# A change to a kernel

A Trainium2 kernel in raw Bass. Each change is traced through the code before it is run; then its result is given, and at the end why.

## The inputs

The reference program's inputs, by name, type and shape:

~~~text
x: float32 [8, 256, 128]
cond_1024: float32 [8, 128]
mask_Bx1x1xS_ff0: float32 [8, 1, 1, 256]
L0_cond_router_W: float32 [256, 8]
L0_cond_router_bias: float32 [8]
L0_cond_w1: float32 [128, 256]
L0_cond_w3: float32 [128, 256]
L0_cond_w2: float32 [256, 128]
L0_cond_W1e: float32 [8, 128, 128]
L0_cond_W2e: float32 [8, 128, 128]
L1_cond_W_router: float32 [8, 256]
L1_cond_router_bias: float32 [8]
L1_cond_s_w1: float32 [2, 256, 128]
L1_cond_s_w3: float32 [2, 256, 128]
L1_cond_s_w2: float32 [2, 128, 256]
L1_cond_r_w1: float32 [8, 128, 128]
L1_cond_r_w2: float32 [8, 128, 128]
L2_cond_W: float32 [128, 256]
L2_cond_b: float32 [128]
L2_cond_alpha: float32 [128]
L3_cond_c_attn_w: float32 [128, 384]
L3_cond_c_attn_b: float32 [384]
L3_cond_c_proj_w: float32 [128, 128]
L3_cond_c_proj_b: float32 [128]
L3_cond_uk_w: float32 [128, 128]
L3_cond_uk_b: float32 [128]
L3_cond_uv_w: float32 [128, 128]
L3_cond_uv_b: float32 [128]
~~~

## The kernel

This version passes the check below. Parts that the changes do not touch are left out, as marked.

~~~python
from contextlib import ExitStack
import numpy as np
import concourse.bass as bass
from concourse import mybir
F32 = mybir.dt.float32
BF16 = mybir.dt.bfloat16
F16 = mybir.dt.float16
U32 = mybir.dt.uint32
ACT = mybir.ActivationFunctionType
ALU = mybir.AluOpType
AX = mybir.AxisListType
P = 128
B, T, D = 8, 256, 128
E = 8
H, HD = 16, 8
G, J = 4, 4
HP = 32
SHARED = (2, 4)
SHARED_SCALE = (0.5 / 3.0, 0.5 / 8.0)
GATE_SCALE = (1.0 / 3.0, 1.0 / 4.0)
CHUNKS = (32,) * 8
STARTS = tuple(sum(CHUNKS[:i]) for i in range(len(CHUNKS)))
NC = len(CHUNKS)
QT = 64
NT = T // QT
NEG = -1.0e5
SC = float(1.0 / np.sqrt(HD))
EPS = 1e-9
XP = 32
ZR = 64
NHT, NHB, NHG = 4, 8, 4
TAIL = 2
QZ_ACT = ((), (), (), ())
CU = (8, 4, 2, 2)
EAGER = .03
MOST_A = 2
KQ3 = 3
INTO, OUT_OF = .165, .08
DENSE = .62
EARLY = {6: 0, 7: 1}
CAUSAL_PE = (0, 1, 2)
SHIFT = 16.0
ONES = 120
PARTS = (57344.0, 32.0, 1.0 / 64)
ROUND = (1.5 * 2 ** 23, 1.5 * 2 ** 13)
LEAST = 3.7e9
FLOOR = 9.0e5
NPT = 8
HW = HD + 1
ACT_LAST = ("E", "S", "K", "Q", "GT")
ENGINES = ("pe", "act", "dve", "pool")
SLACK = {"pe": .1, "act": .05, "dve": .05, "pool": .1}
WINDOW = {"pe": .88, "act": .45, "dve": .88, "pool": .88}
def columns(*parts):
    at, out = 0, {}
    for *name, width in parts:
        out[name[0] if len(name) == 1 else tuple(name)] = (at, width)
        at += width
    return out, at
SMALL, N_SMALL = columns(("cond", P), ("wrx0", E), ("wrt0", E), ("wrx1", E), ("wrt1", E), ("rb0", E), ("rb1", E),
                         ("alpha", 1), ("b2", 1), ("ident", P), ("iota", E), ("selc", E))
UP, N_UP = columns(("w1", 0, 256), ("w3", 0, 256), ("e1", 0, E * P), ("w1", 1, 512), ("w3", 1, 512), ("e1", 1, E * P))
DOWN, N_DOWN = columns(("w2", 0, 256), ("e2", 0, E * P), ("w2", 1, 512), ("e2", 1, E * P))
PIECES = ((0, 0, 512), (0, 512, 1536), (1, 1536, 2560), (1, 2560, 3584))
WS = 256.0
GS = 256.0
BS = 256.0
REC, N_REC = columns(("wh", P), ("wz", P))
ATT, N_ATT = columns(("wq", P), ("wk", P), ("wv", P), ("wp", P), ("uk", G * P), ("uv", P), ("qb", 1), ("kb", 1),
                     ("ukb", G), ("pb", 1), ("uvb", 1), ("vb", P), ("causal", P), ("hm", J),
                     ("sk", 1), ("mk", 1), ("hmk", G * H))
def keys_of(t, kb):
    return min(P, QT * (t + 1) - P * kb)
def combos(t, a):
    return range(a * CU[t], (a + 1) * CU[t])
def diagonal(key):
    return key[4] == key[1] // 2 and key[1] not in CAUSAL_PE
def freed_by(key):
    if key[0] == "S" and diagonal(key):
        return ("SC", *key[1:]), "dve"
    return key, "act" if key[0] in ACT_LAST else "dve"
def costs(key):
    k, c = key[0], key[1] if len(key) > 1 else 0
    if k == "W":
        a, b = PIECES[key[2]][1:]
        return {"act": (.08 + (b - a) * .00085,), "dve": (.16 + (b - a) * .00104,)}
    if k == "Y":
        n = CHUNKS[c] * B
        return {"pe": (.0017 * n * min(512 // n, SHARED[key[2]] if key[3] == "s" else E),)}
    if k == "A":
        return {"pe": ((.66, .34, .23, .275)[c],), "dve": (.6 if c != 2 else .47,)}
    if k == "S":
        return {"pe": (.43 if key[4] == c // 2 and not diagonal(key) else .22,), "act": (.5,)}
    if k == "SC":
        return {"dve": (.6,)}
    if k == "AV":
        return {"pe": (.446 * (c // 2 + 1) + (INTO if c == 2 else 0),)}
    if k == "QZ" and key[2] in QZ_ACT[c] and key[3]:
        return {"act": (.68, .68)}
    if k == "XS" and c < 2:
        return {}
    return {
        "XS": {"act": (.31,), "dve": (.34,)}, "R": {"pe": (.14,), "dve": (.13,)}, "RT": {"act": (.18, .25)},
        "RS": {"dve": (.42, .42)}, "RD": {"dve": (.16, .35)}, "RC": {"dve": (.42, .13)}, "RG": {"pool": (.25,) * 6},
        "GT": {"pe": (.13,), "act": (.27,)}, "SA": {"pe": (.655,), "act": (.5,), "dve": (.61,)},
        "SB": {"pe": (.655,), "dve": (.61,)}, "E": {"pe": (.655,), "act": (.5,)}, "M": {"pe": (.22,), "dve": (.6,)},
        "YE": {"dve": (.36,)}, "YH": {"act": (.31,)}, "YL": {"dve": (.34,)}, "Z": {"act": (.38, .38)}, "C": {"pe": (.655,)},
        "IK": {"pe": (.6,), "dve": (.18, .18, .18, .5, .5, .5, .5, .6, .15)}, "VD": {"dve": (.25, 1.15)},
        "VI": {"pe": (.7,), "dve": (.75,)}, "MB": {"dve": (.14,) * 8}, "X3": {"dve": (.55,)},
        "KP": {"pe": (.86,), "act": (.59,), "dve": (.66,)}, "QP": {"pe": (.86,), "act": (.59,), "dve": (.66,)},
        "K": {"pe": (.43,), "act": (.49,)}, "Q": {"pe": (.43,), "act": (.49,)}, "QZ": {"dve": (.27, .27)},
        "V": {"pe": (.44,), "dve": (.56, .56)}, "L": {"dve": (.15,)}, "MT": {"pe": (.25,), "act": (.17,), "dve": (.4,)},
        "EI": {"act": (.2,)}, "AC": {"act": (.5,)}, "X": {"pe": (.84,), "dve": (.23, .24)},
        "TR": {"pe": (.22,), "dve": (.33,)}, "O": {"pe": (.86,), "dve": (.66,)},
        "STEP": {"pe": (.22,)}, "GATE": {"act": (.18,)}, "SCAN": {"dve": (.2,)}, "NEW": {"act": (.18,)}, "DECAY": {"pool": (.25,)},
    }[k]
def tiling(key):
    k = key[0]
    if k == "S":
        return (P, P) if keys_of(key[1], key[4]) == P else (P, QT)
    if k == "AV":
        return (P if key[1] else QT), HP
    return (P, HP) if k in ("MT", "GT", "VI") else (P, QT) if k == "V" else (P, P)
def landed(key):
    if key[0] == "W":
        return (7.2, 7.7, 9.0, 10.0)[key[2]]
    if key[0] == "Y" and key[1] == 0:
        return (9.0, 14.0)[key[2]]
    return {"XS": 15.0, "IK": 25.0, "MB": 12.0}.get(key[0], 7.0)
def schedule(units):
    chain = [(kind, t) for t in range(T) for kind in ("DECAY", "STEP", "GATE", "SCAN", "NEW")]
    needs, banked, number, queues = {}, set(), {}, {}
    for n, (key, bank, need) in enumerate(units):
# ... lines 134 to 136 left out
    for key in chain:
        kind, t = key
# ... lines 139 to 142 left out
            "DECAY": before_t, "STEP": [(("C", c), "pe")] + before_t, "GATE": [(("STEP", t), "pe")],
            "SCAN": [(("GATE", t), "act"), (("DECAY", t), "pool"), (("Z", c), "act")], "NEW": [(("SCAN", t), "dve")]}[kind]]
    for key in chain + [u[0] for u in units]:
        family = (key[:3] if key[0] in ("R", "SA", "SB", "E", "M", "GT") else key if key[0] == "Y" else
                  key[0] if key[0] in ("STEP", "GATE", "SCAN", "NEW", "DECAY") else "P" if key[0] in ("KP", "QP") else
                  key[0] if key[0] in ("S", "SC", "AV") else key[:2])
        for eng, parts in costs(key).items():
# ... lines 150 to 153 left out
    end = {(("XS", 0), "pool"): 7.0, (("XS", 1), "pool"): 11.3}
# ... lines 155 to 158 left out
    lists, nth, bank_of, before = {eng: [] for eng in ENGINES}, {}, {}, {}
    hb_users, hg_users, sa_users, s_users, av_done = [], [], [], [], [0]
    hb_at, hg_at = {}, {}
    open_at = {NHT: ("NEW", T - 1), NHT + 1: ("NEW", T - 1)}
    def bank():
        at = []
        for i, k in enumerate(users):
            first = (open_at[i], "act") if i >= NHT else None
            free_by = freed_by(k) if k else first
            if (first and first not in end) or (free_by and free_by not in end):
                continue
            at.append((max(end[free_by] if free_by else 0.0, end[first] if first else 0.0) + .1, i))
        return min(at) if at else None
    y_of = lambda k: ("Y", k[1], k[2], "e" if k[0] == "M" else "s", k[3])
    def start(key, part, eng):
        kind, at = key[0], max(free[eng], landed(key))
# ... lines 175 to 189 left out
        if eng == "pe":
# ... lines 191 to 199 left out
                if m not in end:
                    return None
                at = max(at, end[m] - .6)
            if kind in ("M", "SB"):
                if len(hg_users) >= NHG and (y_of(hg_users[-NHG]), "pe") not in end:
                    return None
                if key[1] and any((k, "pe") not in end for k in earlier(key)):
                    return None
            if kind == "SA" and sa_users and (("SB",) + sa_users[-1][1:], "pe") not in end:
                return None
# ... lines 210 to 224 left out
        if eng == "dve":
            if kind == "SC" and s_users.index(("S",) + key[1:]) >= NPT:
                av = (("AV",) + s_users[s_users.index(("S",) + key[1:]) - NPT][1:3], "pe")
                if av not in end:
                    return None
                at = max(at, end[av] + .08)
            if kind in ("M", "SB") and hg_at[key] >= NHG:
                at = max(at, end[y_of(hg_users[hg_at[key] - NHG]), "pe"] + .08)
            if kind == "SA" and sa_users.index(key):
                k = (("SB",) + sa_users[sa_users.index(key) - 1][1:], "dve")
                if k not in end:
                    return None
                at = max(at, end[k] + .03)
        return at
    def earlier(key):
        _, c, l, _ = key
        return ([("M", c - 1, l, i) for i in range(E * CHUNKS[c - 1] * B // 512)] +
                [("SB", c - 1, l, i) for i in range(max(1, SHARED[l] * CHUNKS[c - 1] * B // 512))])
    def switch(key):
        of = tiling(key)
        if of == shape[0]:
            return 0.0
        return INTO if of != (P, P) else OUT_OF
    def fits(key, eng, at, cost):
        if number[key] < 0 or at >= soon[eng] or at + cost <= soon[eng] + SLACK[eng]:
            return True
        k, done = last[eng]
        return cost > WINDOW[eng] and k in ("STEP", "NEW", "SCAN") and at <= done + .15
    def foresee(key, at):
        kind, t = key
        gate = at + .43 if kind == "STEP" else at
        scan = gate + .22 if kind in ("STEP", "GATE") else at
        new = scan + .24 if kind != "NEW" else at
        ready = new + .22
        c = chunk_of(t + 1) if t + 1 < T else None
        ready = 1e9 if c is None or (("C", c), "pe") not in end else max(ready, end[("C", c), "pe"])
        if kind == "STEP":
            soon["act"] = gate
        if kind in ("STEP", "GATE"):
            soon["dve"] = scan
        if kind in ("GATE", "SCAN"):
            soon["act"] = new
        if kind != "DECAY":
            soon["pool"] = new + .23
        if kind == "NEW":
            soon["act"] = ready + .43
        if kind in ("SCAN", "NEW"):
            soon["dve"] = ready + .66
        soon["pe"] = ready
    while queues:
        found = []
        for (eng, family), queue in queues.items():
# ... lines 277 to 283 left out
        t0, eng = min(f[:2] for f in found)
        at, _, _, family = min((f for f in found if f[1] == eng and f[0] <= t0 + EAGER), key=lambda f: f[2:3] + f[:1])
        key, part = queues[eng, family].pop(0)
        if not queues[eng, family]:
            del queues[eng, family]
        kind, parts = key[0], costs(key)[eng]
        if eng == "pe":
# ... lines 291 to 293 left out
            if kind == "E":
                hb_at[key] = len(hb_users)
                hb_users.append(key)
            if kind in ("M", "SB"):
                hg_at[key] = len(hg_users)
                hg_users.append(key)
            if kind == "SA":
                sa_users.append(key)
            if kind == "S":
                s_users.append(key)
            if kind == "AV":
                av_done[0] += 2 * (key[1] // 2 + 1)
        free[eng] = at + parts[part]
        if eng == "pe":
            shape[0] = (QT, QT) if kind == "X" else (QT, HP) if key[:2] == ("AV", 2) else tiling(key)
        lists[eng].append((key, part if len(parts) > 1 else None))
# ... lines 310 to 314 left out
            if kind != "DECAY":
                last[eng] = kind, free[eng]
                foresee(key, at)
    return lists, nth, bank_of, before, hg_at, hb_at, end
def warming(order):
    at = [i for i, (key, _) in enumerate(order) if key[0] == "STEP"]
    out = {}
    for i, j in zip(at, at[1:]):
        work = sum(costs(key)["pe"][0] for key, _ in order[i + 1:j] if key[0] != "MT")
        out[order[i][0][1]] = max(0, round((DENSE - work) / .107))
    return out
def plan():
    units = []
    def add(key, bank, *needs):
        units.append((key, bank, needs))
# ... lines 330 to 335 left out
        for kind in "KQ":
# ... lines 337 to 352 left out
    def qz_engine(t, g, i, by):
        return "act" if g in QZ_ACT[t] and i else "dve", by
    def maxima(t, p):
        for b in (2 * p, 2 * p + 1):
            for a in range(H // 2 // CU[t]):
                gs = sorted({c // 2 for c in combos(t, a)})
                add(("A", t, b, a), True,
                    (("MB",), "dma", "pe"), *[(("K", t2, g), "act", "pe") for g in gs for t2 in range(t + 1)],
                    *[(("QZ", t, c // 2, c % 2), *qz_engine(t, c // 2, c % 2, "pe")) for c in combos(t, a)])
        add(("L", t, p), False, (("A", t, 2 * p + 1, H // 2 // CU[t] - 1), "dve", "dve"))
        add(("MT", t, p), True, (("L", t, p), "dve", "pe"),
            *([(("X", t - 2, p), "pe", "act")] if t >= 2 else []))
        add(("EI", t, p), False, (("MT", t, p), "dve", "act"),
            (("E", NC - 1, 1, E * CHUNKS[-1] * B // 512 - 1), "act", "act"))
# ... lines 367 to 394 left out
    for c in range(NC):
        n = CHUNKS[c] * B
        k = n // P
        for l in range(2):
# ... lines 399 to 417 left out
            add(("RG", c, l), False, (("RC", c, l), "dve", "pool"),
                *([(("GT", c - 1, l), "pe", "pool")] if c else []))
            add(("GT", c, l), True, (("RG", c, l), "pool", "pe"),
                *([(("M", c - 1, l, E * CHUNKS[c - 1] * B // 512 - 1), "pe", "pe")] if c else []))
            f = 512 // n
            fs = min(f, SHARED[l])
            wide = 60 + fs * n * .84, 100 + fs * n * 1.05
# ... lines 425 to 429 left out
            for i in range(E // f):
                add(("E", c, l, i), True, *x, *we)
            for i in range(E // f):
                add(("M", c, l, i), True, (("E", c, l, i), "act", "dve"), (("GT", c, l), "act", "pe"))
                add(("Y", c, l, "e", i), False, (("M", c, l, i), "dve", "pe"),
                    *([(("YE", c - 1, l), "dve", "pe")] if c else []))
            last = [("Y", c, l, "e", i) for i in range(E // f)] + [("Y", c, l, "s", i) for i in range(SHARED[l] // fs)]
# ... lines 437 to 440 left out
        end = STARTS[c] + CHUNKS[c]
# ... lines 442 to 467 left out
def x_users(c, l):
    if c < 0:
        return []
    n = CHUNKS[c] * B
    f = 512 // n
    return ([("R", c, l, r) for r in range((n // P + 1) // 2)] + [("E", c, l, i) for i in range(E // f)] +
            [(s, c, l, i) for s in ("SA", "SB") for i in range(SHARED[l] // min(f, SHARED[l]))])
def chunk_of(t):
    return max(i for i in range(NC) if STARTS[i] <= t)
def build(nc, x_in, small_in, up_in, down_in, rec_in, att_in, maskr_in, out):
    lists, nth, bank_of, before, hg_of, hb_of, _ = plan()
    with ExitStack() as ctx:
        def sb(name, shape, dt=F32):
            return ctx.enter_context(nc.sbuf_tensor(name, shape, dt))
        def ps(name):
            return ctx.enter_context(nc.psum_tensor(name, [P, 512], F32))
        def sem(name):
            return ctx.enter_context(nc.semaphore(name))
# ... lines 486 to 492 left out
        rec = sb("rec", [P, N_REC])
        att = sb("att", [P, N_ATT])
        ident = sb("ident", [P, P], BF16)
        sel = sb("sel", [P, E, P], F16)
        tc = sb("tc", [P, 2, E])
        lg = sb("lg", [P, 2, 4, E])
        th = sb("th", [P, 2, 4, E])
# ... lines 500 to 504 left out
        pick = sb("pick", [P, 2, 4, E])
        both = sb("both", [P, 2, 4, 2, E])
        both_s = sb("both_s", [P, 2, 4, 2, E])
        den2 = sb("den2", [P, 2, 4])
        rcp2 = sb("rcp2", [P, 2, 4])
        zer2 = sb("zer2", [P, 2, 4])
        gr = sb("gr", [P, 4, E])
        g2 = sb("g2", [P, 2, 4, 2 * E], F16)
        gt = sb("gt", [P, 2, 512], F16)
        id16 = sb("id16", [P, P], F16)
        hb = sb("hb", [P, NHB, 512])
        hg = sb("hg", [P, NHG, 512])
        silu = sb("silu", [P, 2, 512])
        sth, sgl = silu[:, 0], silu[:, 1]
# ... lines 519 to 550 left out
        twice = sb("twice", [P, 2, P], BF16)
        jmask = sb("jmask", [P, 2])
        pt = hb[:, 0:NPT, :]
        avs = hg[:, 2:4, :]
        vimgd = kq[:].rearrange("p a b n -> p (a b n)").bitcast(F32).rearrange("p (b d) -> p b d", b=B)
        on = hg[:, 0:2, :]
        onq = sel[:].rearrange("p e n -> p (e n)").bitcast(F32).rearrange("p (a d) -> p a d", d=P)
        rden = sb("rden", [P, 2, H])
        ob = silu[:].rearrange("p a (b q) -> p a b q", b=B)
        raw = qz[:].rearrange("p a b g j q -> p (a b g j q)").bitcast(F32)
# ... lines 561 to 563 left out
        hid = [ps(f"hid{i}") for i in range(NHT - 1)] + [vbk] + cbk
# ... lines 565 to 571 left out
        pe_done = sem("pe_done")
        act_done = sem("act_done")
        dve_done = sem("dve_done")
        dve_link = sem("dve_link")
        act_link = sem("act_link")
        pool_set = sem("pool_set")
        x_hi = sem("x_hi")
        x_split = sem("x_split")
        gates_made = sem("gates_made")
        pool_link = sem("pool_link")
        consts = sem("consts")
        cond_pe = sem("cond_pe")
        gate_pre = sem("gate_pre")
        gate_th = sem("gate_th")
        decay = sem("decay")
        blend = sem("blend")
# ... lines 588 to 590 left out
        def S(name):
            a, n = SMALL[name]
            return small[:, a:a + n]
        def D(l, name, i):
            a, _ = DOWN[name, l]
            return down[:, a + i * P:a + i * P + P]
        def x_part(c, l, part, cols):
            return xsp1[:, part, cols] if l else xsp0[:, c % 2, part, cols]
        def A(name, i=None, w=P):
            a, n = ATT[name]
            return att[:, a:a + n] if i is None else att[:, a + i * w:a + i * w + w]
# ... lines 602 to 605 left out
        for key, _ in lists["pe"]:
# ... lines 607 to 609 left out
        order_of = lambda kinds, eng: [k for k, part in lists[eng] if k[0] in kinds and part in (None, 0)]
        hg_key = sorted(hg_of, key=hg_of.get)
        hb_key = sorted(hb_of, key=hb_of.get)
        kq_key, s_key, sa_key = order_of(("KP", "QP"), "act"), order_of(("S",), "pe"), order_of(("SA",), "act")
        kq_order = {k: i for i, k in enumerate(kq_key)}
        s_order = {k: i for i, k in enumerate(s_key)}
        def cols(c):
            return slice(STARTS[c] * B, (STARTS[c] + CHUNKS[c]) * B)
        block = ctx.enter_context(nc.Block())
        @block.sync
        def _(sp):
            sp.dma_start(small[:], small_in).then_inc(in_small, 16)
            d1_at = DOWN["w2", 1][0]
            for i in (0, 1):
                sp.dma_start(raw[:, PIECES[i][1]:PIECES[i][2]], up_in[:, PIECES[i][1]:PIECES[i][2]]).then_inc(in_up[i], 16)
            sp.dma_start(down[:, 0:d1_at], down_in[:, 0:d1_at]).then_inc(in_down[0], 16)
            sp.dma_start(x[:, cols(1)], x_in[:, cols(1)]).then_inc(in_x[1], 16)
            for i in (2, 3):
                sp.dma_start(raw[:, PIECES[i][1]:PIECES[i][2]], up_in[:, PIECES[i][1]:PIECES[i][2]]).then_inc(in_up[i], 16)
            sp.dma_start(down[:, d1_at:], down_in[:, d1_at:]).then_inc(in_down[1], 16)
            for c in range(2, NC):
                sp.dma_start(x[:, cols(c)], x_in[:, cols(c)]).then_inc(in_x[c], 16)
            sp.dma_start(att[:], att_in).then_inc(in_att, 16)
            sp.dma_start(maskr[:], maskr_in[0:1, :].rearrange("o (x q) -> (o x) q", q=QT)).then_inc(in_mask, 16)
            sp.wait_ge(dve_done, nth["dve", ("W", 1, 3)])
            sp.dma_start(qz[ONES + 1:P].rearrange("p a b g j q -> p (a b g j) q"),
                         crow[ONES + 1:P].rearrange("p (o q) -> p o q", o=1).broadcast_to([P - ONES - 1, 2 * B * G * J, QT])
                         ).then_inc(mask_rows, 16)
            for kind, *key in sorted(order_of(("MT", "O", "MB"), "dve"), key=lambda k: nth["dve", k]):
                sp.wait_ge(dve_done, nth["dve", (kind, *key)])
                if kind == "MB":
                    for r in range(8):
                        for g in range(G):
                            sp.dma_start(kp[ONES + r:ONES + r + 1, g].rearrange("o b (x q) -> o (b x) q", q=QT),
                                         mrow[:, r, :]).then_inc(mask_rows, 16)
                elif kind == "MT":
                    t, p = key
                    for i in range(2):
                        sp.dma_start(qz[ONES:ONES + 1, t % 2, 2 * p + i].rearrange("o g j q -> o (g j) q"),
                                     rows[0:H, 4 * (t % 2) + p, i * QT:i * QT + QT]).then_inc(rows_in[t % 2][p], 16)
                else:
                    t, = key
                    sp.dma_start(out[:, :, t * QT:(t + 1) * QT], ob[:, t % 2, :, :]).then_inc(stored[t % 2], 16)
            for o in range(2):
                sp.wait_ge(stored[o], 16 * (NT // 2))
        @block.gpsimd
        def _(pool):
            def split_x(c):
                n = CHUNKS[c] * B
                pool.wait_ge(in_x[c], 16)
                nc.gpsimd.tensor_copy(xsp0[:, c % 2, 0, 0:n], x[:, cols(c)]).then_inc(x_hi, 1)
                pool.wait_ge(x_hi, c + 1)
                nc.gpsimd.tensor_tensor(xsp0[:, c % 2, 1, 0:n], x[:, cols(c)], xsp0[:, c % 2, 0, 0:n],
                                        ALU.subtract).then_inc(x_split, 1)
            nc.gpsimd.memset(dd[:, :, 0, :, 0], 0.0)
            nc.gpsimd.memset(dd[:, :, 0, :, 2], 1.0).then_inc(pool_set, 1)
            nc.gpsimd.memset(gt[:], 0.0).then_inc(pool_set, 1)
            nc.gpsimd.memset(spread[:], 0.0).then_inc(pool_set, 1)
            for c in (0, 1):
                split_x(c)
            nc.gpsimd.memset(vx[:], 1.0).then_inc(pool_set, 1)
            chain = [0]
            def link(ins):
                chain[0] += 1
                ins.then_inc(pool_link, 1)
            tts, tsc = nc.gpsimd.tensor_tensor, nc.gpsimd.tensor_scalar
            for (kind, *key), part in lists["pool"]:
                if kind == "DECAY":
                    t, = key
                    if t:
                        pool.wait_ge(h_full, t)
                    else:
                        pool.wait_ge(in_rec, 32)
                        pool.wait_ge(consts, 1)
                    tts(dd[:, t % ZR, 1, :, 2], hs[:, t, :], leak[:, 0:1].broadcast_to([P, B]), ALU.mult).then_inc(decay, 1)
                else:
                    c, l = key
                    k = CHUNKS[c] * B // P
                    wide = lambda a: a.rearrange("p (k o) -> p k o", o=1).broadcast_to([P, k, E])
                    if part == 0:
                        pool.wait_ge(dve_done, nth["dve", ("RC", c, l)])
                        if c:
                            pool.wait_ge(pe_done, nth["pe", ("GT", c - 1, l)])
                        if nth["pool", ("RG", c, l)] > 1:
                            pool.wait_ge(gates_made, nth["pool", ("RG", c, l)] - 1)
                    else:
                        pool.wait_ge(pool_link, chain[0])
                    if part == 0:
                        link(tts(pick[:, l, 0:k, :], both[:, l, 0:k, 0, :], both[:, l, 0:k, 1, :], ALU.add))
                    elif part == 1:
                        link(tts(gr[:, 0:k, :], sg[:, l, 0:k, :], wide(rcp2[:, l, 0:k]), ALU.mult))
                    elif part == 2:
                        link(tts(gr[:, 0:k, :], gr[:, 0:k, :], wide(zer2[:, l, 0:k]), ALU.add))
                    elif part == 3:
                        link(tts(gr[:, 0:k, :], gr[:, 0:k, :], pick[:, l, 0:k, :], ALU.mult))
                    elif part == 4:
                        link(nc.gpsimd.tensor_copy(g2[:, l, 0:k, 0:E], gr[:, 0:k, :]))
                    else:
                        tts(g2[:, l, 0:k, E:2 * E], gr[:, 0:k, :], g2[:, l, 0:k, 0:E], ALU.subtract).then_inc(gates_made, 1)
        @block.scalar
        def _(act):
            act.dma_start(x[:, cols(0)], x_in[:, cols(0)]).then_inc(in_x[0], 16)
# ... lines 712 to 716 left out
            def unit(key, part):
# ... lines 718 to 743 left out
                elif kind == "RT":
                    _, c, l = key
                    k = CHUNKS[c] * B // P
                    act.wait_ge(dve_done, nth["dve", ("R", c, l, 1 if k > 2 else 0)])
                    if c:
                        act.wait_ge(gates_made, nth["pool", ("RG", c - 1, l)])
                        act.wait_ge(dve_done, nth["dve", ("RS", c - 1, l)])
                    if part == 0:
                        nc.scalar.activation(th[:, l, 0:k, :], lg[:, l, 0:k, :], ACT.Tanh, scale=0.5).then_inc(act_link, 1)
                        chain[0] += 1
                    else:
                        act.wait_ge(act_link, chain[0])
                        nc.scalar.activation(sg[:, l, 0:k, :], th[:, l, 0:k, :], ACT.Copy, scale=0.5, bias=0.5).then_inc(act_done, 1)
                elif kind == "GT":
                    _, c, l = key
                    n = CHUNKS[c] * B
                    if c:
                        act.wait_ge(pe_done, nth["pe", ("M", c - 1, l, E * CHUNKS[c - 1] * B // 512 - 1)])
                    nc.scalar.activation(gt[0:2 * E, l, 0:n], hid[bank_of[key]][0:2 * E, 0:n], ACT.Copy).then_inc(act_done, 1)
                elif kind == "YH":
                    _, c = key
                    n = CHUNKS[c] * B
                    act.wait_ge(dve_done, nth["dve", ("YE", c, 0)])
                    if c:
                        act.wait_ge(pe_done, max(nth["pe", u] for u in x_users(c - 1, 1)))
                    nc.scalar.activation(xsp1[:, 0, 0:n], x[:, cols(c)], ACT.Copy).then_inc(act_done, 1)
                elif kind == "SA":
# ... lines 771 to 857 left out
        def _(pe):
            def free(key):
                k = before[key]
                if bank_of[key] >= NHT:
                    pe.wait_ge(h_full, T)
                if k:
                    k, eng = freed_by(k)
                    pe.wait_ge(act_done if eng == "act" else dve_done, nth[eng, k])
            def unit(key):
# ... lines 867 to 883 left out
                elif kind == "GT":
                    _, c, l = key
                    k = CHUNKS[c] * B // P
                    pe.wait_ge(gates_made, nth["pool", ("RG", c, l)])
                    for i in range(k):
                        m = pe.matmul(hk[0:2 * E, i * P:i * P + P], g2[:, l, i, :], id16[:], start=True, stop=True)
                elif kind in ("SA", "SB"):
                    _, c, l, j = key
                    x_ready(kind, c, l)
# ... lines 893 to 900 left out
                    f = 512 // n
                    for i in range(f):
                        m = times_x(hk[:, i * n:i * n + n], c, l, "e1", e * f + i)
                elif kind == "M":
                    _, c, l, e = key
                    n = CHUNKS[c] * B
                    pe.wait_ge(act_done, nth["act", ("GT", c, l)])
                    f = 512 // n
                    for i in range(f):
                        m = pe.matmul(hk[:, i * n:i * n + n], sel[:, e * f + i, :], gt[:, l, 0:n], start=True, stop=True)
                elif kind == "Y":
                    _, c, l, of, e = key
                    n = CHUNKS[c] * B
                    shared = of == "s"
                    made = ("SB" if shared else "M", c, l, e)
                    pe.wait_ge(dve_done, nth["dve", made])
                    first = first_y[c, l] == key
                    if first and c:
# ... lines 919 to 1046 left out
            def x_ready(kind, c, l):
                if l:
                    pe.wait_ge(dve_done, nth["dve", ("YL", c)])
                elif c < 2:
                    pe.wait_ge(x_split, c + 1)
                else:
                    pe.wait_ge(dve_done, nth["dve", ("XS", c)])
                if c == 0 and kind[0] in "SE":
                    pe.wait_ge(dve_done, nth["dve", ("W", l, 2 * l + (kind == "E"))])
            def times_x(into, c, l, name, i):
                a, n = UP[name, l][0] + i * P, CHUNKS[c] * B
                for j, (pw, px) in enumerate(((0, 0), (0, 1), (1, 0))):
                    m = pe.matmul(into, up[:, pw, a:a + P], x_part(c, l, px, slice(0, n)), start=j == 0, stop=j == 2)
                return m
# ... lines 1061 to 1084 left out
        def _(dve):
            chain, done = [0], [0]
            def link(ins, wait=True):
                chain[0] += 1
                ins.then_inc(dve_link, 1)
                if wait:
                    dve.wait_ge(dve_link, chain[0])
# ... lines 1092 to 1095 left out
            nc.vector.tensor_copy(ident[:], S("ident"))
            nc.vector.tensor_copy(id16[:], S("ident"))
            for l in range(2):
                tsc(rb5[:, l], S(f"rb{l}"), 0.5, None, ALU.add)
            nc.vector.tensor_copy(sel[:], S("selc").rearrange("p (e o) -> p e o", o=1).broadcast_to([P, E, P]))
            tsc(leak[:], S("alpha"), -1.0, 1.0, ALU.mult, ALU.add)
            tsc(idb[:], S("ident"), 1 / BS, None, ALU.mult)
            link(tsc(b2[:, 0:1], S("b2"), BS, None, ALU.mult))
# ... lines 1104 to 1115 left out
            def unit(key, part):
# ... lines 1117 to 1162 left out
                        link(nc.vector.tensor_reduce(jmask[:], S("ident").rearrange("p (j q) -> p j q", j=2), AX.X, ALU.add))
# ... lines 1164 to 1221 left out
                elif kind == "RD":
# ... lines 1223 to 1227 left out
                    if part == 0:
                        dve.wait_ge(dve_done, nth["dve", ("RS", c, l)])
                        if c:
                            dve.wait_ge(gates_made, nth["pool", ("RG", c - 1, l)])
                        link(tts(both[:, l, 0:k], io, top, ALU.is_equal), wait=False)
                    if part == 1:
                        dve.wait_ge(dve_link, chain[0])
                        link(tts(both_s[:, l, 0:k], both[:, l, 0:k], sg2, ALU.mult))
                        i = nc.vector.tensor_reduce(den2[:, l, 0:k], both_s[:, l, 0:k], AX.XY, ALU.add)
# ... lines 1237 to 1254 left out
                elif kind == "SB":
                    _, c, l, j = key
                    dve.wait_ge(dve_done, nth["dve", ("SA", c, l, j)])
                    hg_free(key)
                    i = stt(hg[:, hg_of[key] % NHG, w], hk[:, w], SHARED_SCALE[l] * GS / WS ** 2, sgl[:, w], ALU.mult, ALU.mult)
                elif kind == "M":
                    _, c, l, e = key
                    dve.wait_ge(act_done, nth["act", ("E", c, l, e)])
                    hg_free(key)
                    i = tts(hg[:, hg_of[key] % NHG, w], hb[:, hb_of["E", c, l, e] % NHB, w], hk[:, w], ALU.mult)
                elif kind == "YE":
                    _, c, l = key
                    a = STARTS[c] * B
                    dve.wait_ge(pe_done, nth["pe", last_y[c, l]])
                    ww = slice(a + w.start, a + w.stop)
                    i = stt(x[:, ww], ybk[l][:, w], 1 / GS, x[:, ww], ALU.mult, ALU.add)
# ... lines 1271 to 1312 left out
                        nc.vector.tensor_reduce(heads[:], S("ident").rearrange("p (h d) -> p h d", d=HD), AX.X, ALU.add)
# ... lines 1314 to 1363 left out
            def hg_free(key):
                i = hg_of[key]
                if i >= NHG:
                    k = hg_key[i - NHG]
                    y = ("Y", k[1], k[2], "e" if k[0] == "M" else "s", k[3])
                    dve.wait_ge(pe_done, nth["pe", y])
# ... lines 1370 to 1380 left out
def padded(a):
    lead = a.shape[:-2]
    out = np.zeros(lead + (G, J, HP), a.dtype)
    for r in range(3):
        out[..., r * HD:(r + 1) * HD] = a.reshape(lead + (G, J, HD))
    return out.reshape(lead + (G * J * HP,))
def constants():
    p = np.arange(P)
    one = lambda cond: cond.astype(np.float32)
    selc = one(np.arange(E) == np.where(p < 2 * E, p % E, -1)[:, None])
# ... lines 1391 to 1393 left out
    return {
        "ident": np.eye(P, dtype=np.float32), "iota": np.tile(np.arange(E, dtype=np.float32), (P, 1)),
# ... lines 1396 to 1401 left out
def kernel(**inputs):
# ... lines 1403 to 1409 left out
    def pack(layout, total, blocks):
        out = np.zeros((P, total), np.float32)
        for name, (at, width) in layout.items():
            out[:, at:at + width] = (blocks if name in blocks else con)[name]
        return out
    L0, L1, L2, L3 = (lambda n, l=l: a[f"L{l}_cond_{n}"] for l in range(4))
    small = pack(SMALL, N_SMALL, {
        "cond": np.tile(a["cond_1024"].T, (1, P // B)), "wrx0": L0("router_W")[:D], "wrt0": L0("router_W")[D:],
# ... lines 1418 to 1439 left out
    args = [nc.dram_tensor(n, v.shape, mybir.dt.from_np(v.dtype), kind="ExternalInput").ap() for n, v in arrays.items()]
    out = nc.dram_tensor("out_dram", (P, B, T), F32, kind="ExternalOutput").ap()
# ... lines 1442 to 1445 left out
~~~

## The check

Each version is built for the chip and then run in the instruction-level simulator with its race detector on. The run must end, and the outputs must be finite and agree with the reference within bounds. A version can fail by a data race, a semaphore race, a deadlock, NaN or inf, wrong values, a read of memory that it has not written, or a refusal by the build. The simulator fills memory that was never written with NaN and refuses most reads of bytes that still belong to an earlier tile. The race detector takes semaphore waits and drains, with what follows from them, as order. Queue order serves between TensorE's matmuls and transposes, except in the row-tile case below; on another engine it does not order a compute instruction's write after an earlier compute instruction's read, whatever the distance. It also counts as data races, when nothing orders them, two engines on one PSUM bank and 32-partition quadrant, reads included; two matmuls from different row tiles of one tiling mode into one bank and quadrant; and two Pool instructions in which different Q7 cores both read or both write the same 16 partitions, the cores being counted from each operand's start partition. A wait on an engine's compute instruction covers its earlier compute instructions. Most reads of SBUF or PSUM bytes last written under another tensor's name are refused, padding included.

## Change 1, to the kernel above

~~~diff
--- before.py
+++ after.py
@@ -28,7 +28,9 @@
 EPS = 1e-9
 XP = 32
 ZR = 64
-NHT, NHB, NHG = 4, 8, 4
+NPT = 8
+NHT, NHB, NHG = 4, 5, 4
+NGB = NPT - NHB
 TAIL = 2
 QZ_ACT = ((), (), (), ())
 CU = (8, 4, 2, 2)
@@ -45,7 +47,6 @@
 ROUND = (1.5 * 2 ** 23, 1.5 * 2 ** 13)
 LEAST = 3.7e9
 FLOOR = 9.0e5
-NPT = 8
 HW = HD + 1
 ACT_LAST = ("E", "S", "K", "Q", "GT")
 ENGINES = ("pe", "act", "dve", "pool")
@@ -101,9 +102,9 @@
         return {}
     return {
         "XS": {"act": (.31,), "dve": (.34,)}, "R": {"pe": (.14,), "dve": (.13,)}, "RT": {"act": (.18, .25)},
-        "RS": {"dve": (.42, .42)}, "RD": {"dve": (.16, .35)}, "RC": {"dve": (.42, .13)}, "RG": {"pool": (.25,) * 6},
-        "GT": {"pe": (.13,), "act": (.27,)}, "SA": {"pe": (.655,), "act": (.5,), "dve": (.61,)},
-        "SB": {"pe": (.655,), "dve": (.61,)}, "E": {"pe": (.655,), "act": (.5,)}, "M": {"pe": (.22,), "dve": (.6,)},
+        "RS": {"dve": (.42, .42)}, "RD": {"dve": (.16, .35)}, "RC": {"dve": (.42, .13)}, "RG": {"pool": (.25,) * 4},
+        "GT": {"pe": (.44,), "act": (.5,)}, "SA": {"pe": (.655,), "act": (.5,), "dve": (.61,)},
+        "SB": {"pe": (.655,), "dve": (.61,)}, "E": {"pe": (.655,), "act": (.5,)}, "M": {"dve": (.6,)}, "GB": {"pool": (.68,)},
         "YE": {"dve": (.36,)}, "YH": {"act": (.31,)}, "YL": {"dve": (.34,)}, "Z": {"act": (.38, .38)}, "C": {"pe": (.655,)},
         "IK": {"pe": (.6,), "dve": (.18, .18, .18, .5, .5, .5, .5, .6, .15)}, "VD": {"dve": (.25, 1.15)},
         "VI": {"pe": (.7,), "dve": (.75,)}, "MB": {"dve": (.14,) * 8}, "X3": {"dve": (.55,)},
@@ -120,7 +121,7 @@
         return (P, P) if keys_of(key[1], key[4]) == P else (P, QT)
     if k == "AV":
         return (P if key[1] else QT), HP
-    return (P, HP) if k in ("MT", "GT", "VI") else (P, QT) if k == "V" else (P, P)
+    return (P, HP) if k in ("MT", "VI") else (P, QT) if k == "V" else (P, P)
 def landed(key):
     if key[0] == "W":
         return (7.2, 7.7, 9.0, 10.0)[key[2]]
@@ -143,7 +144,7 @@
             "DECAY": before_t, "STEP": [(("C", c), "pe")] + before_t, "GATE": [(("STEP", t), "pe")],
             "SCAN": [(("GATE", t), "act"), (("DECAY", t), "pool"), (("Z", c), "act")], "NEW": [(("SCAN", t), "dve")]}[kind]]
     for key in chain + [u[0] for u in units]:
-        family = (key[:3] if key[0] in ("R", "SA", "SB", "E", "M", "GT") else key if key[0] == "Y" else
+        family = (key[:3] if key[0] in ("R", "SA", "SB", "E", "M", "GT", "GB") else key if key[0] == "Y" else
                   key[0] if key[0] in ("STEP", "GATE", "SCAN", "NEW", "DECAY") else "P" if key[0] in ("KP", "QP") else
                   key[0] if key[0] in ("S", "SC", "AV") else key[:2])
         for eng, parts in costs(key).items():
@@ -159,6 +160,7 @@
     lists, nth, bank_of, before = {eng: [] for eng in ENGINES}, {}, {}, {}
     hb_users, hg_users, sa_users, s_users, av_done = [], [], [], [], [0]
     hb_at, hg_at = {}, {}
+    gb_users, gb_after, decays = [], {}, [0]
     open_at = {NHT: ("NEW", T - 1), NHT + 1: ("NEW", T - 1)}
     def bank():
         at = []
@@ -200,10 +202,10 @@
                 if m not in end:
                     return None
                 at = max(at, end[m] - .6)
-            if kind in ("M", "SB"):
+            if kind == "SB":
                 if len(hg_users) >= NHG and (y_of(hg_users[-NHG]), "pe") not in end:
                     return None
-                if key[1] and any((k, "pe") not in end for k in earlier(key)):
+                if key[1] and any((k, next(iter(costs(k)))) not in end for k in earlier(key)):
                     return None
             if kind == "SA" and sa_users and (("SB",) + sa_users[-1][1:], "pe") not in end:
                 return None
@@ -228,13 +230,32 @@
                 if av not in end:
                     return None
                 at = max(at, end[av] + .08)
-            if kind in ("M", "SB") and hg_at[key] >= NHG:
+            if kind == "SB" and hg_at[key] >= NHG:
                 at = max(at, end[y_of(hg_users[hg_at[key] - NHG]), "pe"] + .08)
+            if kind == "M":
+                if key[1] and any((k, next(iter(costs(k)))) not in end for k in earlier(key)):
+                    return None
+                if len(hg_users) >= NHG:
+                    y = (y_of(hg_users[-NHG]), "pe")
+                    if y not in end:
+                        return None
+                    at = max(at, end[y] + .08)
             if kind == "SA" and sa_users.index(key):
                 k = (("SB",) + sa_users[sa_users.index(key) - 1][1:], "dve")
                 if k not in end:
                     return None
                 at = max(at, end[k] + .03)
+        if eng == "pool" and kind == "GB":
+            if len(gb_users) >= NGB:
+                m = (("M",) + gb_users[-NGB][1:], "dve")
+                if m not in end:
+                    return None
+                at = max(at, end[m] + .08)
+            if decays[0] > 1:
+                scan = (("SCAN", decays[0] - 1), "dve")
+                if scan not in end:
+                    return None
+                at = max(at, end[scan] + .05)
         return at
     def earlier(key):
         _, c, l, _ = key
@@ -247,6 +268,8 @@
         return INTO if of != (P, P) else OUT_OF
     def fits(key, eng, at, cost):
         if number[key] < 0 or at >= soon[eng] or at + cost <= soon[eng] + SLACK[eng]:
+            return True
+        if key[0] == "GB" and decays[0] > 1 and at <= end[("SCAN", decays[0] - 1), "dve"] + .2:
             return True
         k, done = last[eng]
         return cost > WINDOW[eng] and k in ("STEP", "NEW", "SCAN") and at <= done + .15
@@ -294,7 +317,7 @@
             if kind == "E":
                 hb_at[key] = len(hb_users)
                 hb_users.append(key)
-            if kind in ("M", "SB"):
+            if kind == "SB":
                 hg_at[key] = len(hg_users)
                 hg_users.append(key)
             if kind == "SA":
@@ -303,6 +326,14 @@
                 s_users.append(key)
             if kind == "AV":
                 av_done[0] += 2 * (key[1] // 2 + 1)
+        if kind == "M":
+            hg_at[key] = len(hg_users)
+            hg_users.append(key)
+        if kind == "GB":
+            gb_after[key] = len(gb_users), decays[0] if decays[0] > 1 else 0
+            gb_users.append(key)
+        if kind == "DECAY":
+            decays[0] += 1
         free[eng] = at + parts[part]
         if eng == "pe":
             shape[0] = (QT, QT) if kind == "X" else (QT, HP) if key[:2] == ("AV", 2) else tiling(key)
@@ -315,7 +346,7 @@
             if kind != "DECAY":
                 last[eng] = kind, free[eng]
                 foresee(key, at)
-    return lists, nth, bank_of, before, hg_at, hb_at, end
+    return lists, nth, bank_of, before, hg_at, hb_at, gb_after, end
 def warming(order):
     at = [i for i, (key, _) in enumerate(order) if key[0] == "STEP"]
     out = {}
@@ -418,7 +449,9 @@
             add(("RG", c, l), False, (("RC", c, l), "dve", "pool"),
                 *([(("GT", c - 1, l), "pe", "pool")] if c else []))
             add(("GT", c, l), True, (("RG", c, l), "pool", "pe"),
-                *([(("M", c - 1, l, E * CHUNKS[c - 1] * B // 512 - 1), "pe", "pe")] if c else []))
+                *([(("GB", c - 1, l, E * CHUNKS[c - 1] * B // 512 - 1), "pool", "act")] if c else []))
+            for i in range(E * n // 512):
+                add(("GB", c, l, i), False, (("GT", c, l), "act", "pool"))
             f = 512 // n
             fs = min(f, SHARED[l])
             wide = 60 + fs * n * .84, 100 + fs * n * 1.05
@@ -430,7 +463,7 @@
             for i in range(E // f):
                 add(("E", c, l, i), True, *x, *we)
             for i in range(E // f):
-                add(("M", c, l, i), True, (("E", c, l, i), "act", "dve"), (("GT", c, l), "act", "pe"))
+                add(("M", c, l, i), False, (("E", c, l, i), "act", "dve"), (("GB", c, l, i), "pool", "dve"))
                 add(("Y", c, l, "e", i), False, (("M", c, l, i), "dve", "pe"),
                     *([(("YE", c - 1, l), "dve", "pe")] if c else []))
             last = [("Y", c, l, "e", i) for i in range(E // f)] + [("Y", c, l, "s", i) for i in range(SHARED[l] // fs)]
@@ -475,7 +508,7 @@
 def chunk_of(t):
     return max(i for i in range(NC) if STARTS[i] <= t)
 def build(nc, x_in, small_in, up_in, down_in, rec_in, att_in, maskr_in, out):
-    lists, nth, bank_of, before, hg_of, hb_of, _ = plan()
+    lists, nth, bank_of, before, hg_of, hb_of, gb_of, _ = plan()
     with ExitStack() as ctx:
         def sb(name, shape, dt=F32):
             return ctx.enter_context(nc.sbuf_tensor(name, shape, dt))
@@ -493,7 +526,7 @@
         rec = sb("rec", [P, N_REC])
         att = sb("att", [P, N_ATT])
         ident = sb("ident", [P, P], BF16)
-        sel = sb("sel", [P, E, P], F16)
+        onq = sb("onq", [P, 4, P])
         tc = sb("tc", [P, 2, E])
         lg = sb("lg", [P, 2, 4, E])
         th = sb("th", [P, 2, 4, E])
@@ -509,10 +542,10 @@
         rcp2 = sb("rcp2", [P, 2, 4])
         zer2 = sb("zer2", [P, 2, 4])
         gr = sb("gr", [P, 4, E])
-        g2 = sb("g2", [P, 2, 4, 2 * E], F16)
-        gt = sb("gt", [P, 2, 512], F16)
+        gw = sb("gw", [P, 2, 2, 2, P])
+        gt = sb("gt", [P, 2, 512])
         id16 = sb("id16", [P, P], F16)
-        hb = sb("hb", [P, NHB, 512])
+        hb = sb("hb", [P, NPT, 512])
         hg = sb("hg", [P, NHG, 512])
         silu = sb("silu", [P, 2, 512])
         sth, sgl = silu[:, 0], silu[:, 1]
@@ -551,10 +584,10 @@
         twice = sb("twice", [P, 2, P], BF16)
         jmask = sb("jmask", [P, 2])
         pt = hb[:, 0:NPT, :]
+        gb = hb[:, NHB:NPT, :]
         avs = hg[:, 2:4, :]
         vimgd = kq[:].rearrange("p a b n -> p (a b n)").bitcast(F32).rearrange("p (b d) -> p b d", b=B)
         on = hg[:, 0:2, :]
-        onq = sel[:].rearrange("p e n -> p (e n)").bitcast(F32).rearrange("p (a d) -> p a d", d=P)
         rden = sb("rden", [P, 2, H])
         ob = silu[:].rearrange("p a (b q) -> p a b q", b=B)
         raw = qz[:].rearrange("p a b g j q -> p (a b g j q)").bitcast(F32)
@@ -577,7 +610,7 @@
         pool_set = sem("pool_set")
         x_hi = sem("x_hi")
         x_split = sem("x_split")
-        gates_made = sem("gates_made")
+        pool_done = sem("pool_done")
         pool_link = sem("pool_link")
         consts = sem("consts")
         cond_pe = sem("cond_pe")
@@ -610,6 +643,7 @@
         order_of = lambda kinds, eng: [k for k, part in lists[eng] if k[0] in kinds and part in (None, 0)]
         hg_key = sorted(hg_of, key=hg_of.get)
         hb_key = sorted(hb_of, key=hb_of.get)
+        gb_key = sorted(gb_of, key=gb_of.get)
         kq_key, s_key, sa_key = order_of(("KP", "QP"), "act"), order_of(("S",), "pe"), order_of(("SA",), "act")
         kq_order = {k: i for i, k in enumerate(kq_key)}
         s_order = {k: i for i, k in enumerate(s_key)}
@@ -663,7 +697,7 @@
                                         ALU.subtract).then_inc(x_split, 1)
             nc.gpsimd.memset(dd[:, :, 0, :, 0], 0.0)
             nc.gpsimd.memset(dd[:, :, 0, :, 2], 1.0).then_inc(pool_set, 1)
-            nc.gpsimd.memset(gt[:], 0.0).then_inc(pool_set, 1)
+            nc.gpsimd.memset(gw[:], 0.0).then_inc(pool_set, 1)
             nc.gpsimd.memset(spread[:], 0.0).then_inc(pool_set, 1)
             for c in (0, 1):
                 split_x(c)
@@ -673,7 +707,12 @@
                 chain[0] += 1
                 ins.then_inc(pool_link, 1)
             tts, tsc = nc.gpsimd.tensor_tensor, nc.gpsimd.tensor_scalar
+            made = {"DECAY": 0, "gates": 0}
+            spread_last = False
             for (kind, *key), part in lists["pool"]:
+                if spread_last:
+                    pool.wait_ge(pool_done, made["gates"])
+                spread_last = kind == "GB"
                 if kind == "DECAY":
                     t, = key
                     if t:
@@ -682,6 +721,21 @@
                         pool.wait_ge(in_rec, 32)
                         pool.wait_ge(consts, 1)
                     tts(dd[:, t % ZR, 1, :, 2], hs[:, t, :], leak[:, 0:1].broadcast_to([P, B]), ALU.mult).then_inc(decay, 1)
+                    made["DECAY"] += 1
+                elif kind == "GB":
+                    c, l, e = key
+                    i, after = gb_of[kind, c, l, e]
+                    pool.wait_ge(act_done, nth["act", ("GT", c, l)])
+                    if i >= NGB:
+                        pool.wait_ge(dve_done, nth["dve", ("M",) + gb_key[i - NGB][1:]])
+                    if after:
+                        pool.wait_ge(blend, after)
+                    pool.wait_ge(decay, made["DECAY"])
+                    if made["gates"]:
+                        pool.wait_ge(pool_done, made["gates"])
+                    pool.wait_ge(pool_link, chain[0])
+                    nc.gpsimd.partition_broadcast(gb[:, i % NGB, :], gt[HP * e:HP * e + 1, l, :], channels=P).then_inc(pool_done, 1)
+                    made["gates"] += 1
                 else:
                     c, l = key
                     k = CHUNKS[c] * B // P
@@ -690,8 +744,8 @@
                         pool.wait_ge(dve_done, nth["dve", ("RC", c, l)])
                         if c:
                             pool.wait_ge(pe_done, nth["pe", ("GT", c - 1, l)])
-                        if nth["pool", ("RG", c, l)] > 1:
-                            pool.wait_ge(gates_made, nth["pool", ("RG", c, l)] - 1)
+                        if made["gates"]:
+                            pool.wait_ge(pool_done, made["gates"])
                     else:
                         pool.wait_ge(pool_link, chain[0])
                     if part == 0:
@@ -700,12 +754,11 @@
                         link(tts(gr[:, 0:k, :], sg[:, l, 0:k, :], wide(rcp2[:, l, 0:k]), ALU.mult))
                     elif part == 2:
                         link(tts(gr[:, 0:k, :], gr[:, 0:k, :], wide(zer2[:, l, 0:k]), ALU.add))
-                    elif part == 3:
-                        link(tts(gr[:, 0:k, :], gr[:, 0:k, :], pick[:, l, 0:k, :], ALU.mult))
-                    elif part == 4:
-                        link(nc.gpsimd.tensor_copy(g2[:, l, 0:k, 0:E], gr[:, 0:k, :]))
                     else:
-                        tts(g2[:, l, 0:k, E:2 * E], gr[:, 0:k, :], g2[:, l, 0:k, 0:E], ALU.subtract).then_inc(gates_made, 1)
+                        tts(gw[:, l, 0:k].rearrange("p k o (r m) -> p k o r m", m=HP)[:, :, :, :, 0],
+                            gr[:, 0:k, :].rearrange("p k (r o) -> p k o r", o=2),
+                            pick[:, l, 0:k, :].rearrange("p k (r o) -> p k o r", o=2), ALU.mult).then_inc(pool_done, 1)
+                        made["gates"] += 1
         @block.scalar
         def _(act):
             act.dma_start(x[:, cols(0)], x_in[:, cols(0)]).then_inc(in_x[0], 16)
@@ -746,7 +799,7 @@
                     k = CHUNKS[c] * B // P
                     act.wait_ge(dve_done, nth["dve", ("R", c, l, 1 if k > 2 else 0)])
                     if c:
-                        act.wait_ge(gates_made, nth["pool", ("RG", c - 1, l)])
+                        act.wait_ge(pool_done, nth["pool", ("RG", c - 1, l)])
                         act.wait_ge(dve_done, nth["dve", ("RS", c - 1, l)])
                     if part == 0:
                         nc.scalar.activation(th[:, l, 0:k, :], lg[:, l, 0:k, :], ACT.Tanh, scale=0.5).then_inc(act_link, 1)
@@ -758,8 +811,8 @@
                     _, c, l = key
                     n = CHUNKS[c] * B
                     if c:
-                        act.wait_ge(pe_done, nth["pe", ("M", c - 1, l, E * CHUNKS[c - 1] * B // 512 - 1)])
-                    nc.scalar.activation(gt[0:2 * E, l, 0:n], hid[bank_of[key]][0:2 * E, 0:n], ACT.Copy).then_inc(act_done, 1)
+                        act.wait_ge(pool_done, nth["pool", ("GB", c - 1, l, E * CHUNKS[c - 1] * B // 512 - 1)])
+                    nc.scalar.activation(gt[:, l, 0:2 * n], hid[bank_of[key]][:, 0:2 * n], ACT.Copy).then_inc(act_done, 1)
                 elif kind == "YH":
                     _, c = key
                     n = CHUNKS[c] * B
@@ -884,9 +937,10 @@
                 elif kind == "GT":
                     _, c, l = key
                     k = CHUNKS[c] * B // P
-                    pe.wait_ge(gates_made, nth["pool", ("RG", c, l)])
-                    for i in range(k):
-                        m = pe.matmul(hk[0:2 * E, i * P:i * P + P], g2[:, l, i, :], id16[:], start=True, stop=True)
+                    pe.wait_ge(pool_done, nth["pool", ("RG", c, l)])
+                    for o in range(2):
+                        for i in range(k):
+                            m = pe.transpose(hk[:, (o * k + i) * P:(o * k + i + 1) * P], gw[:, l, i, o, :], S("ident"))
                 elif kind in ("SA", "SB"):
                     _, c, l, j = key
                     x_ready(kind, c, l)
@@ -901,13 +955,6 @@
                     f = 512 // n
                     for i in range(f):
                         m = times_x(hk[:, i * n:i * n + n], c, l, "e1", e * f + i)
-                elif kind == "M":
-                    _, c, l, e = key
-                    n = CHUNKS[c] * B
-                    pe.wait_ge(act_done, nth["act", ("GT", c, l)])
-                    f = 512 // n
-                    for i in range(f):
-                        m = pe.matmul(hk[:, i * n:i * n + n], sel[:, e * f + i, :], gt[:, l, 0:n], start=True, stop=True)
                 elif kind == "Y":
                     _, c, l, of, e = key
                     n = CHUNKS[c] * B
@@ -1097,7 +1144,6 @@
             nc.vector.tensor_copy(id16[:], S("ident"))
             for l in range(2):
                 tsc(rb5[:, l], S(f"rb{l}"), 0.5, None, ALU.add)
-            nc.vector.tensor_copy(sel[:], S("selc").rearrange("p (e o) -> p e o", o=1).broadcast_to([P, E, P]))
             tsc(leak[:], S("alpha"), -1.0, 1.0, ALU.mult, ALU.add)
             tsc(idb[:], S("ident"), 1 / BS, None, ALU.mult)
             link(tsc(b2[:, 0:1], S("b2"), BS, None, ALU.mult))
@@ -1228,7 +1274,7 @@
                     if part == 0:
                         dve.wait_ge(dve_done, nth["dve", ("RS", c, l)])
                         if c:
-                            dve.wait_ge(gates_made, nth["pool", ("RG", c - 1, l)])
+                            dve.wait_ge(pool_done, nth["pool", ("RG", c - 1, l)])
                         link(tts(both[:, l, 0:k], io, top, ALU.is_equal), wait=False)
                     if part == 1:
                         dve.wait_ge(dve_link, chain[0])
@@ -1260,8 +1306,10 @@
                 elif kind == "M":
                     _, c, l, e = key
                     dve.wait_ge(act_done, nth["act", ("E", c, l, e)])
+                    dve.wait_ge(pool_done, nth["pool", ("GB", c, l, e)])
                     hg_free(key)
-                    i = tts(hg[:, hg_of[key] % NHG, w], hb[:, hb_of["E", c, l, e] % NHB, w], hk[:, w], ALU.mult)
+                    i = tts(hg[:, hg_of[key] % NHG, w], hb[:, hb_of["E", c, l, e] % NHB, w],
+                            gb[:, gb_of["GB", c, l, e][0] % NGB, w], ALU.mult)
                 elif kind == "YE":
                     _, c, l = key
                     a = STARTS[c] * B
~~~

### Trace

1. The diff, hunk by hunk.
- Constants: NHB goes from 8 to 5, NPT = 8 moves up, NGB = 3.
- costs and tiling: RG has 4 parts, M is dve only, GB is new on pool, GT tiles (P, P).
- schedule: GB becomes a family. hg slots for M are handed out on dve. gb_after holds (index, decay count).
- plan: GB(c,l,0..3) needs GT on act. M has no bank and needs GB. GT needs the last GB of chunk c-1.
- build: sel and g2 go. onq is its own tensor. gw is [P,2,2,2,P] F32, gt is F32, hb has NPT slots, gb = hb[:, 5:8]. gates_made becomes pool_done.
- pool: memset of gw instead of gt, `spread_last` wait, GB does `partition_broadcast`, RG part 3 writes gw.
- act: RT and GT wait on pool_done. The GT copy covers [:, 0:2n].
- pe: GT is 4 fp32 transposes, and the M block goes.
- dve: the sel fill goes, RD waits on pool_done, M reads gb.

2. Shapes. n = 32·8 = 256, k = 2, f = 2, E//f = 4, and E·n//512 = 4 GB units. RG writes gw[p,l,k,o,32r] = gr[p,k,2r+o]·pick, for r = 0..3 and o = 0,1. The memset covers the other columns. The old hi plus lo pair summed to this same product, so the value is kept.

3. Transposes. For (o,i) the output columns are (0,0) 0:128, (0,1) 128:256, (1,0) 256:384 and (1,1) 384:512. That is 512 fp32, one bank, all 128 partitions. Partition 32r of block (o,i) holds expert 2r+o for tokens i·128 onward. The Trainium skill, PSUM — Partial Sum Buffer, states that a transpose writes its input dtype and that four transposes packed in one bank are fine since nothing accumulates. Input, `S("ident")` and hk are all F32. The act copy reads 0:512, all of it just written.

4. Layout against hb. GB e reads `gt[HP * e:HP * e + 1, l, :]`, partitions 0, 32, 64, 96 for e = 0..3. Columns 0:256 hold expert 2e and 256:512 hold expert 2e+1. E writes expert `e * f + i` at columns i·n, and the two match. The old M matmul gave the same ordering.

5. Does `nth["pool", ...]` match pool_done? The nth assignment (lines 310 to 314) is left out. The removed line waited `gates_made >= nth["pool", RG] - 1`, and gates_made was incremented once per RG. So nth on pool counts finished non-DECAY units, with DECAY numbered below zero as the `number[key] < 0` test suggests. RG's last part and each GB now increment pool_done once each in list order. The totals are 16 RG + 64 GB = 80, one increment per unit, so the count agrees.

6. Can two increments meet one wait? GB waits `pool_done >= made["gates"]` before issuing, RG part 0 does too, and the entry after a GB waits through `spread_last`. A GB may fall between RG parts 2 and 3. In that case part 3 first waits for that GB. Each increment therefore follows the previous one. If there were a GB with made["DECAY"] = 0, its wait `decay >= 0` would pass at once.

7. Pool neighbours and Q7 cores. The GB read starts at partition 32e but counts as core 0, so for e > 0 other pool readers of those partitions, on other cores, must be ordered with it.
- Before GB: it waits on decay (all DECAYs), pool_done (RG part 3, earlier GB) and pool_link (RG parts 0 to 2).
- The opening memsets and split_x come earlier on the same engine, and a wait covers earlier instructions. The first GB waits pool_done ≥ 1 from an RG.
- After GB: the next entry waits pool_done for it.
Both sides of every GB are fenced.

8. gw. RG(0,l) part 3 writes after the memset. It waits pool_link on part 2, which covers the earlier memset. The pe read waits `pool_done >= nth RG`. The overwrite in chunk c waits `pe_done >= nth["pe", ("GT", c - 1, l)]` at part 0. With the gt memset gone, every gt byte read by GB is written by the GT copy of [:, l, 0:512], awaited through `act_done`.

9. gt overwrite. The act GT waits for GB(c-1,l,3). GB units of one (c,l) share a family queue, so index 3 is last and its count covers 0 to 2. The act's wait for the pe GT is in the omitted head of unit and is unchanged. The bank is freed by act, since GT is in ACT_LAST.

10. gb slots. Trips i = 0,1,2 use hb slots 5,6,7 with no prior user. Trip 3 reuses slot 5 after `dve_done >= nth M` of gb_key[0]. The last trip, i = 63, uses slot 5 after M of gb_key[60]. The sort on (index, decays) orders by index. M waits on its own GB. E now cycles slots % 5, 0 to 4, apart from gb. The act's slot-free wait is left out.

11. Does pt collide with gb? pt covers slots 0:8 of the same tensor hb, so the name is the same. Its writes are the S exponentials on act and, for the diagonal key block of t = 3, the SC adds on dve, in omitted code. Before the change, slots up to 7 were read by M after the last E as well, so the hazard of a pt write after an M read existed for every slot. The new GB write precedes its M read, so any wait that covers the final M units also covers it. The printed `free` makes banks ≥ NHT wait for `h_full >= T`, which follows the last chunk's C. The wait that guards pt itself is not printed.

12. Removed pe M block. Its waits were `act_done` on GT, now held by GB, and the bank free wait, no longer needed. onq lost its alias to sel, whose fill is also gone, and its writes and reads are omitted. hg order for M follows dve placement, and start demands that the Y four slots back is already placed.

13. Deadlock. Each new wait (M of gb_users[-3], `blend >= after` with SCAN(after-1) in end, the last GB of c-1) targets a unit already placed by start. blend's increments are omitted. Value `after` fits one increment per SCAN through t = after-1. Circular stalls inside the planner, between three gb slots, four hg slots and five hb slots, cannot be fully run here because start is partly omitted.

14. Space. The changes per partition are: gt +2048 bytes, gw +4096, g2 −256, and sel to onq 0 (2048 each). hb stays at 8·2048. Net growth is 5888 bytes, and the total cannot be formed. On the legality of `partition_broadcast` from a one-partition source, the Trainium skill does not say. Both operands are in SBUF, which GpSimd may use.

15. Weighing. No printed line shows a certain fault. The open risks are a build refusal (SBUF growth or the broadcast operand), a planner stall, and a pt and gb race in omitted code. The riskiest new access is the broadcast's write into gb beside other pool work and M's read. It is closed by `pool.wait_ge(dve_done, nth["dve", ("M",) + gb_key[i - NGB][1:]])` and the `spread_last` wait. The forecast is a pass.

Verdict before the run: it passes the check (chance of passing: 62 in 100).

### Result

The version passed the check.

## Why change 1 passed

A near version failed with a data race:

~~~text
RaceCondition: Serialization hazard (Pool instruction with Q7 core 6 reading SBUF partitions 96-111 then Pool instruction with Q7 core 0 reading SBUF partitions 96-111): the earlier instruction is Pool instruction #38 and engine Pool is only synchronized with Pool instructions through #37 when the current instruction issues; two Q7 cores both reading, or both writing, the same 16 SBUF partitions at the same time can corrupt data and hang the Pool engine (seen on trn2 hardware). Make the Pool engine wait for the earlier instruction's completion before it issues the current one.
Earlier instruction:
[cut]
~~~

From that version to this one (the hunks that bear on the fault; 3 others are left out):

~~~diff
--- before.py
+++ after.py
@@ -708,5 +708,10 @@
                 ins.then_inc(pool_link, 1)
             tts, tsc = nc.gpsimd.tensor_tensor, nc.gpsimd.tensor_scalar
+            made = {"DECAY": 0, "gates": 0}
+            spread_last = False
             for (kind, *key), part in lists["pool"]:
+                if spread_last:
+                    pool.wait_ge(pool_done, made["gates"])
+                spread_last = kind == "GB"
                 if kind == "DECAY":
                     t, = key
@@ -717,4 +722,5 @@
                         pool.wait_ge(consts, 1)
                     tts(dd[:, t % ZR, 1, :, 2], hs[:, t, :], leak[:, 0:1].broadcast_to([P, B]), ALU.mult).then_inc(decay, 1)
+                    made["DECAY"] += 1
                 elif kind == "GB":
                     c, l, e = key
@@ -725,5 +731,10 @@
                     if after:
                         pool.wait_ge(blend, after)
+                    pool.wait_ge(decay, made["DECAY"])
+                    if made["gates"]:
+                        pool.wait_ge(pool_done, made["gates"])
+                    pool.wait_ge(pool_link, chain[0])
                     nc.gpsimd.partition_broadcast(gb[:, i % NGB, :], gt[HP * e:HP * e + 1, l, :], channels=P).then_inc(pool_done, 1)
+                    made["gates"] += 1
                 else:
                     c, l = key
@@ -748,4 +759,5 @@
                             gr[:, 0:k, :].rearrange("p k (r o) -> p k o r", o=2),
                             pick[:, l, 0:k, :].rearrange("p k (r o) -> p k o r", o=2), ALU.mult).then_inc(pool_done, 1)
+                        made["gates"] += 1
         @block.scalar
         def _(act):
~~~

The riskiest place is the new `partition_broadcast` beside other Pool work. Its source `gt[HP * e:HP * e + 1, l, :]` starts at partition 0, 32, 64 or 96. The deciding rule comes from the message: two Q7 cores must not read the same 16 partitions unless the engine waits for the earlier instruction's completion. Cores are counted from the operand's start partition, so with e = 3 core 0 reads at partition 96, while DECAY and RG operands start at 0 and core 6 reads 96-111. The Trainium skill's GPSIMD Engine Reference adds that consecutive Pool instructions are no barrier between cores.

The near version issued the broadcast after waits on other engines only. Its message shows core 6 then core 0 on 96-111, with #38 not awaited. The names are cut, but GB with e = 3 is the only printed Pool read that starts at partition 96, and the printed Pool loop reads with core 6 only in DECAY and the RG parts. This version adds `pool.wait_ge(decay, made["DECAY"])`, `pool.wait_ge(pool_done, made["gates"])` and `pool.wait_ge(pool_link, chain[0])` before it, covering every earlier unit. The opposite order, a Pool instruction after the broadcast, is fenced by the `spread_last` wait; no run of a version lacking only that wait is shown. The kernel before the change had no broadcast, and its printed Pool operands all start at partition 0. The simulator pass settles nothing about the chip.

The trace in hindsight. Step 7 decided it: it counted the broadcast's read as core 0 and found waits on both sides. Step 15 ranked the `gb` write as riskiest; the message points at the `gt` read and the waits before the broadcast, though not by name. Steps 5, 9, 10, 11, 12 and 13 rested on left-out lines, step 5 on a guess about `nth`. The result settles, for the build and simulator, the 5888 bytes of growth, the broadcast operand, the planner stall, the `pool_done` count and the `pt` and `gb` overlap.

To carry over. When a change adds a Pool instruction whose operand starts at a partition other than 0, count its Q7 cores from that start, and check that a wait or an explicit drain orders it after the earlier Pool instructions, of every kind, in which a different Q7 core reads the same 16 partitions that it reads, or writes the same 16 that it writes, and that later such Pool instructions are ordered after it in the same way.
